# A change to a kernel

A Trainium2 kernel in raw Bass. Each change is traced through the code before it is run; then its result is given, and at the end why.

## The inputs

From the reference program:

~~~python
kernel_name = 'mk_hybrid_d1_jaxref_r8_8c02e3'
~~~

The reference program's inputs, by name, type and shape:

~~~text
L0_attn_a_x: float32 [8, 512, 128]
L0_attn_a_W_qkv: float32 [128, 384]
L0_attn_a_W_out: float32 [128, 128]
L0_attn_b_w_qkv: float32 [384, 128]
L0_attn_b_w_ky: float32 [128, 128]
L0_attn_b_w_proj: float32 [128, 128]
L0_ffn_sg_w: float32 [256, 128]
L0_ffn_su_w: float32 [256, 128]
L0_ffn_sd_w: float32 [128, 256]
L0_ffn_router_w: float32 [8, 128]
L0_ffn_routing_bias: float32 [8]
L0_ffn_wg: float32 [8, 256, 128]
L0_ffn_wu: float32 [8, 256, 128]
L0_ffn_wd: float32 [8, 128, 256]
~~~

## The kernel

This version passes the check below. Parts that the changes do not touch are left out, as marked.

~~~python
from contextlib import ExitStack
import numpy as np
import concourse.bass as bass
from concourse import mybir
F32 = mybir.dt.float32
F32R = mybir.dt.float32r
I32 = mybir.dt.int32
ALU = mybir.AluOpType
ACT = mybir.ActivationFunctionType
AX = mybir.AxisListType
B, T, D = 8, 512, 128
H, HD = 16, 8
# ... lines 13 to 51 left out
    earlier = np.triu(np.ones((128, 128)), 1)
    tables["earlier"] = np.concatenate([earlier, np.ones((128, 128))], 1)
    tables["steps"] = np.tile(np.arange(MOST) * 128, (128, 1))
    tables["before"] = np.tile(np.tril(np.ones((ROUTED, ROUTED)), -1).reshape(1, -1), (128, 1))
# ... lines 56 to 68 left out
def build(nc, x_in, ins, out):
    ctx = ExitStack()
    with ctx:
# ... lines 72 to 75 left out
        psum = ctx.enter_context(nc.psum_tensor("psum", [128, 8, 512], F32))
        def bank(n, width=512):
            return psum[:, n, 0:width]
        x_res = sb("x_res", [128, (B + 2) * TT * D])
        const = {k: sb(k, [128, w], F32R if k == "earlier" else F32) for k, w in CONSTANTS.items() if not k.startswith("rope")}
# ... lines 81 to 89 left out
        def xs(n, t=0, tiles=1):
            return x_res[:, bass.ds((n - 1) * (TT * D) + t * D, tiles * D)]
        starts = {engine: [] for engine in ("tensor", "vector", "scalar", "pool")}
        def signals(engine, prefix, passed=1.0, **steps):
# ... lines 94 to 118 left out
        class Norm:
# ... lines 120 to 152 left out
            def scalar_copy(self, a, n, frm):
                a.wait_ge(self.turned, n + 1)
                a.wait_ge(self.used, n * self.used_count - self.used_before)
                nc.scalar.copy(xT[:], bank(frm)).then_inc(self.xT_ready, 1)
# ... lines 157 to 172 left out
        tiles = lambda ap: ap.rearrange("p (t n) -> p t n", t=TT)
        A_STEPS = range(1, B + 2)
        AHEAD = 2
        def a_sums(pe, b):
            pe.wait_ge(a_feat, 2 * b)
            pe.wait_ge(a_v, b)
            for t in range(TT):
                mm = nc.tensor.matmul(bank(5, D + 1), tiles(k_feat)[:, t, :], v_ones[:, (b - 1) % 2, t, :],
                                      start=t == 0, stop=t == TT - 1)
            mm.then_inc(a_sum, 1)
        def a_numerators(pe, b):
            pe.wait_ge(a_bd, 2 * b)
            for t in range(TT):
                mm = nc.tensor.matmul(num_den(5)[:, t, 0:D + H], tiles(q_feat)[:, t, :], kv_bd,
                                      start=True, stop=True)
            mm.then_inc(a_num, 1)
        def a_output(pe, b):
# ... lines 190 to 193 left out
            for t in range(TT):
                mm = nc.tensor.transpose(tiles(bank(7))[:, t, :], o_tok[:, t, :], ident[:])
            mm.then_inc(a_oT, 1)
            pe.wait_ge(a_oTc, b)
            for t in range(TT):
                mm = nc.tensor.matmul(tiles(bank(5))[:, t, :], oT[:, t * 128:(t + 1) * 128], w["w_a"][:, 5 * D:6 * D],
# ... lines 200 to 206 left out
        def a_project_tokens(pe, n, weight):
            for t in range(TT):
                mm = nc.tensor.matmul(tiles(bank(n))[:, t, :], xT[:, t * 128:(t + 1) * 128], weight, start=True, stop=True)
# ... lines 210 to 325 left out
        def a_copy_output(a, b):
            a.wait_ge(a_oT, b)
            a.wait_ge(a_y, b - 1)
            nc.scalar.copy(oT[:], bank(7)).then_inc(a_oTc, 1)
# ... lines 330 to 335 left out
        def a_scalar_step(a, b):
            if b <= B:
                a.wait_ge(a_vm, b + 1)
                a.wait_ge(a_sum, b - 1)
                nc.scalar.copy(v_ones[:, b % 2, :, 0:D], tiles(bank(7))).then_inc(a_v, 1)
# ... lines 341 to 359 left out
        def attn_a_pool(p):
# ... lines 361 to 370 left out
                    nc.gpsimd.tensor_copy(const["earlier"][:], earlier_room).then_inc(split_low, 1)
# ... lines 372 to 377 left out
            sends = (0, 5, 8, 11, 14, 2 * ffn_1.tiles(0))
# ... lines 379 to 393 left out
        y_scattered = [sem(f"y_scattered{k}") for k in range(2)]
# ... lines 395 to 399 left out
        def marks_of(first, last):
            return r_rows[:].rearrange("p (k n) -> p k n", n=ROW)[:, first:last, D]
# ... lines 402 to 405 left out
        y_out = sb("y_out", [128, 2, 4, 128])
# ... lines 407 to 429 left out
        PAGED = {"first": 29, "middle": 25, "last": 25}
        RANKS_READ = {"first": 33, "middle": 36, "last": 28}
        ROWS = {"first": 37, "middle": 32, "last": 32}
        SOON_TABLE = 45
        LINKS = {"first": 49, "middle": 42, "last": 38}
# ... lines 435 to 452 left out
        class Experts:
            def __init__(self, name, previous, chunks, shared_first, shared_after, adds_after, led=False):
                self.previous, self.led, self.chunks = previous, led, chunks
                self.shared_first, self.shared_after, self.adds_after = shared_first, shared_after, adds_after
                self.following = NothingFollows()
                self.all_pairs, self.all_quads = (PAGES + 1) // 2, (PAGES + 3) // 4
# ... lines 459 to 461 left out
                self.first_in_rest = 7 if led else 4
                self.offset = IC * len(shared_first)
                self.scored = B - self.first_late + 3
                self.lead_from = self.all_pairs - 9
                (self.turned, self.logits, self.ranks, self.gate_up, self.quad_turned, self.h_turned, self.down,
                 self.shared_y) = (sem(f"{name}_{k}") for k in (
                     "turned", "logits", "ranks", "gate_up", "quad_turned", "h_turned", "down", "shared_y"))
                (self.hat, self.xT_ready, self.x_high, self.exp_ready, self.silu, self.quad_copied, self.h_copied,
                 self.quad_out) = (sem(f"{name}_{k}") for k in (
                     "hat", "xT_ready", "x_high", "exp_ready", "silu", "quad_copied", "h_copied", "quad_out"))
# ... lines 472 to 476 left out
                self.quads_earlier = previous.all_quads if led else 0
                self.batches_earlier = B if led else 0
                self.columns = {}
                self.items, self.down_bank, self.turn_bank_order = self.orders()
            def orders(self):
                items = [("shared", b, c) for b in self.shared_first for c in range(IC)]
                down = [("shared", b) for b in self.shared_first]
                late_turn = lambda n: [("turn", self.batch_turned(n))] if self.first_late <= self.batch_turned(n) <= B else []
                turns = [user for n in range(self.offset) for user in late_turn(n)] + [("quad", 0)]
                for j in range(self.all_pairs):
                    items.append(("pair", j))
                    if j > 1 and j % 2 == 0:
                        down.append(("quad", j // 2 - 1))
                    if j % 2 == 0 and j // 2 + 1 < self.all_quads:
                        turns.append(("quad", j // 2 + 1))
                    for b in self.shared_after.get(j, ()):
                        items += [("shared", b, c) for c in range(IC)]
                        down.append(("shared", b))
                    turns += late_turn(j + self.offset)
                down.append(("quad", self.all_quads - 1))
                return items, down, turns
            def batch_turned(self, n):
                return n + self.first_late - 1
            def wait_batch(self, eng, b):
                eng.wait_ge(self.x, b)
            def first_of(self, c):
                return 1 + sum(self.chunks[:c])
            def last_of(self, c):
                return sum(self.chunks[:c + 1])
            def chunk_ending(self, b):
                return [c for c in range(len(self.chunks)) if b <= self.last_of(c)][0]
            def tiles(self, c):
                return TT * self.chunks[c]
            def own(self, c):
                return slice((self.first_of(c) - 1) * TT, self.last_of(c) * TT)
            def kind(self, c):
                return "first" if c == 0 else "last" if c == len(self.chunks) - 1 else "middle"
            def chain_at(self, c, n):
                return sum(LINKS[self.kind(k)] for k in range(c)) + n
            def is_early(self, b):
                return b <= self.early
            def turn_room(self, b):
                return bank(4 if self.is_early(b) else 6)
            def logit_bank(self, b):
                return psum[:, 4 if self.is_early(b) else 7, 0:TT * ROUTED]
            def rank_room(self, c, first, last):
                return psum[:, 7 if c == len(self.chunks) - 1 else 4, (MOST + first) * ROUTED:(MOST + last) * ROUTED]
            def parts_of(self, b):
                at = 2 * T * (b - 1)
                if self.led and b in (5, 6):
                    return parts[:, b - 5]
                if self.led and b > 6:
                    at = 2 * T * (b - 3)
                return stacks[:, at:at + 2 * T].rearrange("p (a n) -> p a n", a=2)
            def turned_x(self, b):
                return x_rows[:, B - 1].rearrange("p t n -> p (t n)") if not self.led and self.is_early(b) else xT[:]
            def row_tile(self, b, t):
                return rows_marked[:, b - 1, t, 0:D] if self.led else x_rows[:, b - 1, t, :]
            def slot(self, n, s):
                return slots_marked[:, n % 4, s, 0:D] if self.led else slot_rows[:, n % 4, s, :]
            def pair_slots(self, j):
                return [i for i in (2 * j, 2 * j + 1) if i < PAGES]
            def quad_slots(self, n):
                return 4 * n, min(4, PAGES - 4 * n)
            def last_pair_item(self, n):
                return self.items.index(("pair", 2 * n + 1))
            def wait_read(self, v, k):
                if k < 0:
                    return
                kind, *which = self.items[k]
                if kind == "shared":
                    v.wait_ge(self.shared_y, self.shared_count(which[0]))
                else:
                    v.wait_ge(self.h_turned, which[0] + 1)
            def shared_count(self, b):
                return 1 + [c for kind, c in self.down_bank if kind == "shared"].index(b)
            def wait_down_bank(self, pe, user):
                at = self.down_bank.index(user)
                if at == 0:
                    c = len(self.chunks) - 2
                    pe.wait_ge(self.x_low, self.early)
                    pe.wait_ge(self.chain, self.chain_at(c, RANKS_READ[self.kind(c)]))
# ... lines 559 to 565 stand in the diff
                at = self.turn_bank_order.index(user)
                if at == 0:
                    return
                kind, n = self.turn_bank_order[at - 1]
                if kind == "quad":
                    pe.wait_ge(self.quad_copied, n + 1)
                else:
                    pe.wait_ge(self.x_low, n)
            def turn(self, pe, b):
                pe.wait_ge(self.hat, TT * b)
                if self.is_early(b):
                    if b > 1:
                        pe.wait_ge(self.x_low, b - 1)
                        pe.wait_ge(self.logit_ready, b - 1)
                    elif self.led:
                        self.previous.wait_sums_read(pe)
                else:
                    self.wait_turn_bank(pe, ("turn", b))
                for t in range(TT):
                    mm = nc.tensor.transpose(self.turn_room(b)[:, t * 128:(t + 1) * 128], self.row_tile(b, t), ident[:])
                mm.then_inc(self.turned, 1)
            def tensor_logits(self, pe, b):
                pe.wait_ge(loaded, 16 * len(rest_loads))
                pe.wait_ge(self.xT_ready, b)
                if self.is_early(b):
                    pe.wait_ge(self.x_low, b)
                if b > 1:
                    pe.wait_ge(self.logit_ready, b - 1)
                for t in range(TT):
                    mm = nc.tensor.matmul(self.logit_bank(b)[:, t * ROUTED:(t + 1) * ROUTED],
                                          self.turned_x(b)[:, t * 128:(t + 1) * 128], w["w_router"][:], start=True, stop=True)
                mm.then_inc(self.logits, 1)
            def tensor_ranks(self, pe, c):
                pe.wait_ge(self.chain, self.chain_at(c, CHOSEN))
                if self.led and c < len(self.chunks) - 1:
                    pe.wait_ge(self.logit_ready, self.early)
                pe.wait_ge(split_low, 1)
                earlier, ones = const["earlier"][:, 0:128], const["earlier"][:, 128:256]
                some = lambda first, last: chosen[:, first * ROUTED:last * ROUTED]
                gt = self.tiles(c)
                nc.tensor.matmul(self.rank_room(c, 0, gt), earlier, some(0, gt), start=True, stop=False, skip_group_check=True)
                for n in range(1, gt + 1):
                    mm = nc.tensor.matmul(self.rank_room(c, n, gt + 1), ones, some(0, gt + 1 - n), start=False, stop=n == gt,
                                          skip_group_check=True)
                mm.then_inc(self.ranks, 1)
            def shared_gate_up(self, pe, b, c):
                k = self.items.index(("shared", b, c))
                if c == 0:
                    pe.wait_ge(self.x_low, b)
                if k > 1:
                    pe.wait_ge(self.hidden, k - 1)
                for g in range(2):
                    for n, (wp, xp) in enumerate(PRODUCTS):
                        mm = nc.tensor.matmul(bank(2 * (k % 2) + g), w_shared[:, g, wp, c * 128:(c + 1) * 128],
                                              self.parts_of(b)[:, xp, :], start=n == 0, stop=n == 2)
                mm.then_inc(self.gate_up, 1)
            def shared_down(self, pe, b):
                k = self.items.index(("shared", b, 0))
                pe.wait_ge(self.hidden, k + IC)
                self.wait_down_bank(pe, ("shared", b))
                for t in range(TT):
                    for c in range(IC):
                        at = 2 * INNER + c * D
                        mm = nc.tensor.matmul(tiles(bank(4))[:, t, :], hidden[:, (k + c) % 8, t * 128:(t + 1) * 128],
                                              w["w_expert"][:, at:at + D], start=c == 0, stop=c == IC - 1)
                mm.then_inc(self.shared_y, 1)
            def loaded_by(self, n):
                return 16 * ((self.quads_earlier + 3 - n % 4) // 4 + n // 4 + 1)
            def quad_turn(self, pe, n):
                pe.wait_ge(x_loaded[n % 4], self.loaded_by(n))
                self.wait_turn_bank(pe, ("quad", n))
                for s in range(self.quad_slots(n)[1]):
                    mm = nc.tensor.transpose(bank(6)[:, s * 128:(s + 1) * 128], self.slot(n, s), ident[:])
                mm.then_inc(self.quad_turned, 1)
            def pair_gate_up(self, pe, j):
                k, n = self.items.index(("pair", j)), j // 2
# ... lines 642 to 668 left out
            def pair_down(self, pe, j):
# ... lines 670 to 672 left out
                for m, i in enumerate(self.pair_slots(j)):
                    for c in range(IC):
                        at = (m * IC + c) * 128
                        mm = nc.tensor.matmul(tiles(bank(4))[:, i % 4, :], hidden_turned[:, j % 2, at:at + 128],
                                              w["w_expert"][:, bass.ds(self.columns[j][m] + (2 * INNER + c * D), D)],
                                              start=c == 0, stop=c == IC - 1)
                mm.then_inc(self.down, 1)
# ... lines 680 to 696 left out
            def tensor(self, pe):
                for n in range(self.offset):
                    b, c = self.shared_first[n // IC], n % IC
                    self.shared_gate_up(pe, b, c)
                    if self.led and n == 1:
                        self.previous.finish_tensor(pe)
                    if self.led and n == 2:
                        self.previous.wait_done(pe)
                    if n == self.scored + 1:
                        self.tensor_ranks(pe, len(self.chunks) - 1)
                    if n > 0 and c == 0:
                        self.shared_down(pe, b - 1)
                    self.late_tensor(pe, n)
                self.shared_down(pe, self.shared_first[-1])
                self.quad_turn(pe, 0)
                for j in range(self.all_pairs):
                    self.pair_gate_up(pe, j)
                    if j + self.offset == self.scored + 1:
                        self.tensor_ranks(pe, len(self.chunks) - 1)
                    if j > 0:
                        self.pair_turn(pe, j - 1)
                    if j > 1:
                        self.pair_down(pe, j - 2)
                    if j % 2 == 0 and j // 2 + 1 < self.all_quads:
                        self.quad_turn(pe, j // 2 + 1)
                    for b in self.shared_after.get(j, ()):
                        self.tensor_shared(pe, b)
                    self.late_tensor(pe, j + self.offset)
                    for n in TENSOR_LEAD.get(j - self.lead_from, ()):
                        self.following.tensor_step(pe, n)
                self.pair_down(pe, self.all_pairs - 2)
                self.pair_turn(pe, self.all_pairs - 1)
                self.pair_down(pe, self.all_pairs - 1)
                for k in range(self.all_pairs - self.lead_from, LEAD_STEPS):
                    for n in TENSOR_LEAD.get(k, ()):
                        self.following.tensor_step(pe, n)
            def scalar_hat(self, a, b):
                a.wait_ge(self.bias_ready, b)
                for t in range(TT):
                    nc.scalar.activation(self.row_tile(b, t), xs(b, t), ACT.Identity, bias=f_nbias[:, t:t + 1],
                                         scale=f_rstd[:, t:t + 1]).then_inc(self.hat, 1)
            def scalar_parts(self, a, b):
                a.wait_ge(self.turned, b)
                a.wait_ge(self.logits, b - 1)
                nc.scalar.copy(self.turned_x(b), self.turn_room(b)).then_inc(self.xT_ready, 1)
                if self.led and b in (5, 6):
                    self.previous.wait_parts_stored(a)
                nc.scalar.copy(self.parts_of(b)[:, 0, :], self.turn_room(b)).then_inc(self.x_high, 1)
            def scalar_exp(self, a, c):
                first, last = self.first_of(c) - 1, self.last_of(c)
                a.wait_ge(self.logit_ready, last)
                if c > 0:
                    a.wait_ge(self.chain, self.chain_at(c - 1, 1))
                nc.scalar.activation(passed_room[:, 0:self.tiles(c) * ROUTED], logit_room[:, first * TT * ROUTED:last * TT * ROUTED],
                                     ACT.Exp, scale=-1.0).then_inc(self.exp_ready, 1)
            def shared_silu(self, a, b, c):
                k = self.items.index(("shared", b, c))
                a.wait_ge(self.gate_up, k + 1)
                if k > 1:
                    a.wait_ge(self.hidden, k - 1)
                nc.scalar.activation(silu_out[:, k % 2, :], bank(2 * (k % 2)), ACT.Silu).then_inc(self.silu, 1)
            def pair_silu(self, a, j):
                k, many = self.items.index(("pair", j)), len(self.pair_slots(j))
                a.wait_ge(self.gate_up, k + 1)
                if k > 1:
                    a.wait_ge(self.hidden, k - 1)
                first = 2 * (k % 2)
                nc.scalar.activation(silu_out[:, k % 2, 0:many * INNER].rearrange("p (m n) -> p m n", m=many),
                                     psum[:, first:first + many, 0:INNER], ACT.Silu).then_inc(self.silu, 1)
            def pair_copy(self, a, j):
                width = len(self.pair_slots(j)) * INNER
                a.wait_ge(self.h_turned, j + 1)
                if j > 1:
                    a.wait_ge(self.down, j - 1)
                nc.scalar.copy(hidden_turned[:, j % 2, 0:width], bank(5, width)).then_inc(self.h_copied, 1)
            def quad_copy(self, a, n):
                width = self.quad_slots(n)[1] * 128
                a.wait_ge(self.quad_turned, n + 1)
# ... lines 775 to 781 stand in the diff
                    a.wait_ge(y_scattered[n % 2], self.scattered_by(n - 2))
                elif n > 1:
                    a.wait_ge(y_stored[n % 2], 16 * (n // 2))
                nc.scalar.copy(y_out[:, n % 2, 0:many, :], tiles(bank(4))[:, 0:many, :]).then_inc(self.quad_out, 1)
            def quad_store(self, a, n):
                if self.led:
                    return
                first, many = self.quad_slots(n)
                a.wait_ge(self.quad_out, n + 1)
                nc.scalar.dma_start(y_sorted[first * 128:(first + many) * 128, :].rearrange("(s p) d -> p s d", p=128),
                                    y_out[:, n % 2, 0:many, :]).then_inc(y_stored[n % 2], 16)
            def scalar_shared(self, a, b):
                self.shared_silu(a, b, 0)
                self.shared_silu(a, b, 1)
            def lead_scalar(self, a, k):
                if 1 <= k <= self.early:
                    self.scalar_hat(a, k)
                if 1 <= k - 1 <= self.early:
                    self.scalar_parts(a, k - 1)
                if k in (5, 8):
                    self.scalar_exp(a, (5, 8).index(k))
            def late_scalar(self, a, n):
                if n == self.scored:
                    self.scalar_exp(a, len(self.chunks) - 1)
                if self.first_late + n <= B:
                    self.scalar_hat(a, self.first_late + n)
                if self.first_late <= self.batch_turned(n) <= B:
                    self.scalar_parts(a, self.batch_turned(n))
            def scalar(self, a):
                for n in range(self.offset):
                    self.shared_silu(a, self.shared_first[n // IC], n % IC)
                    self.late_scalar(a, n)
                self.quad_copy(a, 0)
                for j in range(self.all_pairs):
                    self.pair_silu(a, j)
                    if j > 0:
                        self.pair_copy(a, j - 1)
                    if j % 2 == 0 and j // 2 + 1 < self.all_quads:
# ... lines 820 to 825 stand in the diff
                        self.scalar_shared(a, b)
# ... lines 827 to 836 stand in the diff
            def pool_rstd(self, p, b):
                p.wait_ge(self.var_ready, b)
                nc.gpsimd.tensor_tensor(f_rstd[:], f_var_eps[:], neg_half[:], ALU.pow).then_inc(self.rstd_ready, 1)
            def send(self, p, c, first=0, last=None):
                if first == 0:
                    p.wait_ge(self.chain, self.chain_at(c, ROWS[self.kind(c)]))
                    if c == 0:
                        p.wait_ge(x_zeroed, 32)
                        if self.led:
                            p.wait_ge(marked, 1)
                gt, at = self.tiles(c), self.own(c).start
                for k in range(first, 2 * gt if last is None else min(last, 2 * gt)):
                    n, t = divmod(k, gt)
                    out, row = x_sorted, self.row_tile((at + t) // TT + 1, t % TT)
                    if self.led:
                        out, row = x_marked, rows_marked[:, (at + t) // TT, t % TT, :]
                        if k == gt:
                            self.mark_second(p, c)
                    nc.gpsimd.indirect_dma_start(
                        out=out, out_offset=bass.IndirectOffsetOnAxis(ap=rows_of[:, n, at + t:at + t + 1], axis=0),
                        in_=row, in_offset=None).then_inc(self.sent_soon if c == 0 else self.sent, 16)
                    pause(p)
            def scattered_by(self, n):
                return sum(16 * self.quad_slots(k)[1] for k in range(n % 2, n + 1, 2))
            def mark_second(self, p, c):
                if c == 0:
                    p.wait_ge(self.sent_soon, 16 * self.tiles(0))
                else:
                    p.wait_ge(self.sent, 16 * (sum(2 * self.tiles(k) for k in range(1, c)) + self.tiles(c)))
                own = self.own(c)
                nc.gpsimd.tensor_copy(marks_of(own.start, own.stop),
# ... lines 868 to 880 stand in the diff
                for n in (quads - 2, quads - 1):
                    sp.wait_ge(y_scattered[n % 2], self.scattered_by(n))
                if b > 4:
                    sp.wait_ge(self.x, b - 4)
                for n in range(2):
                    first = 1 + n * B * T + (b - 1) * T
                    sp.dma_start(fetched[:, b % 4, n], y_token[first:first + T, :].rearrange("(t p) d -> p t d", p=128)
                                 ).then_inc(z_loaded[b % 4], 16)
            def fetch_tile(self, p, b, n, t):
                at = (b - 1) * TT + t
                nc.gpsimd.indirect_dma_start(
                    out=fetched[:, b % 4, n, t, :], out_offset=None,
                    in_=y_sorted[0:pages_of(self.last_of(self.chunk_ending(b))) * 128, :],
                    in_offset=bass.IndirectOffsetOnAxis(ap=rows_of[:, n, at:at + 1], axis=0)
                    ).then_inc(rows_back[b % 4], 16)
            def wait_fetch(self, p, b):
                c = self.chunk_ending(b)
                if b == 1:
                    p.wait_ge(self.sent_soon, 16 * 2 * self.tiles(0))
                    p.wait_ge(self.sent, 16 * 2 * (TT * B - self.tiles(0)))
                if b in (self.first_of(c), self.first_in_rest):
                    quads = self.quads_earlier + (pages_of(self.last_of(c)) + 3) // 4
                    for k in range(2):
                        p.wait_ge(y_stored[k], 16 * ((quads + 1 - k) // 2))
                if b > 4:
                    p.wait_ge(self.x, b - 4)
            def fetch(self, p, b, first=0, last=2 * TT):
                if first == 0:
                    self.wait_fetch(p, b)
                for k in range(first, last):
                    self.fetch_tile(p, b, k // TT, k % TT)
                    if b <= 4:
                        pause(p)
            def late_fetch(self, p, k):
                b, k = self.first_in_rest + k // (2 * TT), k % (2 * TT)
                if b > B:
                    return
                if k == 0:
                    self.wait_fetch(p, b)
                self.fetch_tile(p, b, k // TT, k % TT)
            def lead_pool(self, p, k):
                if 1 <= k + 1 <= self.early:
                    self.pool_rstd(p, k + 1)
                if k == 15:
                    self.pool_rstd(p, self.first_late)
                if 10 <= k < 18:
                    self.send(p, 0, 3 * (k - 10), 3 * (k - 9))
                if k == 19:
                    self.pool_rstd(p, B)
                if 18 <= k:
                    self.send(p, 1, 3 * (k - 18), 3 * (k - 17))
            def pool(self, p):
                if self.led:
                    self.send(p, 1, 3 * (2 * DUS + 3 - 18))
                    self.send(p, len(self.chunks) - 1)
                    for n in range(self.all_quads):
                        self.scatter(p, n)
                else:
                    self.send(p, len(self.chunks) - 1)
                    p.wait_ge(a_sum, B + 1)
                    nc.gpsimd.memset(values[:], 0.0).then_inc(set_values, 1)
                    self.fetch(p, 1)
                    self.fetch(p, 2, 0, TT)
                    self.following.pool_step(p, -16)
                    self.fetch(p, 2, TT, 2 * TT)
                    self.fetch(p, 3, 0, TT)
                    self.following.pool_step(p, -6)
                    self.fetch(p, 3, TT, 2 * TT)
            def sync(self, sp):
                if not self.led:
                    sp.wait_ge(a_feat, 2 * (B + 1))
                for n in range(self.all_quads):
                    first, many = self.quad_slots(n)
                    if n == 0:
                        sp.wait_ge(self.sent_soon, 16 * 2 * self.tiles(0))
                    if n == self.quads_soon:
                        sp.wait_ge(self.sent, 16 * 2 * (TT * B - self.tiles(0)))
                    if n > 3:
                        sp.wait_ge(self.quad_turned, n - 3)
                        if self.led:
                            sp.wait_ge(marks_read, 2 * n - 6)
                    into, rows = (slots_marked, x_marked) if self.led else (slot_rows, x_sorted)
                    sp.dma_start(into[:, n % 4, 0:many, :],
                                 rows[first * 128:(first + many) * 128, :].rearrange("(s p) d -> p s d", p=128)
                                 ).then_inc(x_loaded[n % 4], 16)
                    if self.led and n == 14:
                        for b in range(1, self.last_of(0) + 1):
                            self.load_results(sp, b)
                if self.led:
                    for b in range(self.first_of(1), self.last_of(1) + 1):
# ... lines 971 to 979 stand in the diff
                sp.dma_start(out[(b - 1) * T:b * T, :].rearrange("(t p) d -> p t d", p=128), tiles(xs(b, 0, TT))
                             ).then_inc(stored, 16)
            def vector_stats(self, v, b):
                self.previous.wait_batch(v, b)
                for t in range(TT):
                    nc.vector.bn_stats(f_stats[:, t, :], xs(b, t)).then_inc(self.stats_done, 1)
                v.wait_ge(self.stats_done, TT * b)
                v.wait_ge(self.hat, TT * (b - 1))
                for t in range(TT):
                    nc.vector.bn_aggr(f_mean_var[:, t, :], f_stats[:, t, :]).then_inc(self.mean_done, 1)
                v.wait_ge(self.mean_done, TT * b)
                nc.vector.tensor_scalar(f_var_eps[:], f_mean_var[:, :, 1], LN_EPS, None, ALU.add).then_inc(self.var_ready, 1)
            def vector_bias(self, v, b):
                v.wait_ge(self.rstd_ready, b)
                nc.vector.scalar_tensor_tensor(f_nbias[:], f_mean_var[:, :, 0], -1.0, f_rstd[:], ALU.mult, ALU.mult
                                               ).then_inc(self.bias_ready, 1)
            def vector_low(self, v, b):
                v.wait_ge(self.x_high, b)
                part = self.parts_of(b)
                nc.vector.tensor_tensor(part[:, 1, :], self.turn_room(b), part[:, 0, :].bitcast(F32), ALU.subtract
                                        ).then_inc(self.x_low, 1)
            def rooms(self, c):
                gt = self.tiles(c)
                of = lambda room, n, k: room[:, n * MOST * k:n * MOST * k + gt * k]
                route = [by_expert(of(route_room, n, ROUTED)) for n in range(3)]
                choice = [by_expert(of(choice_room, n, ROUTED)) for n in range(2)]
                best = [of(best_room, n, 1) for n in range(6)]
                return route, choice, best
            def spread(self, c, ap):
                return ap.unsqueeze(2).broadcast_to([128, self.tiles(c), ROUTED])
            def repeated(self, c, ap):
                return ap.unsqueeze(1).broadcast_to([128, self.tiles(c), ROUTED])
            def vector_logits_of(self, v, b):
                v.wait_ge(loaded, 16 * len(rest_loads))
                v.wait_ge(self.logits, b)
                room = logit_room[:, (b - 1) * TT * ROUTED:b * TT * ROUTED]
                nc.vector.tensor_tensor(by_expert(room), by_expert(self.logit_bank(b)),
                                        w["router_bias"][:].unsqueeze(1).broadcast_to([128, TT, ROUTED]), ALU.add
                                        ).then_inc(self.logit_ready, 1)
            def vector_first(self, v, c):
                at = self.chain_at(c, 0)
                (prob, left, score), (first, _), best = self.rooms(c)
                rank = self.repeated(c, const["choice_rank"][:])
                tt = nc.vector.tensor_tensor
                v.wait_ge(self.exp_ready, c + 1)
                nc.vector.tensor_scalar(score, by_expert(passed_room[:, 0:self.tiles(c) * ROUTED]), 1.0, None, ALU.add
                                        ).then_inc(self.chain, 1)
                v.wait_ge(self.chain, at + 1)
                nc.vector.reciprocal(prob, score).then_inc(self.chain, 1)
                v.wait_ge(self.chain, at + 2)
                nc.vector.tensor_reduce(best[0], prob, AX.X, ALU.max).then_inc(self.chain, 1)
                v.wait_ge(self.chain, at + 3)
                tt(score, prob, self.spread(c, best[0]), ALU.is_equal).then_inc(self.chain, 1)
                v.wait_ge(self.chain, at + 4)
                tt(score, score, rank, ALU.mult).then_inc(self.chain, 1)
                v.wait_ge(self.chain, at + 5)
                nc.vector.tensor_reduce(best[1], score, AX.X, ALU.max).then_inc(self.chain, 1)
                v.wait_ge(self.chain, at + 6)
                tt(first, score, self.spread(c, best[1]), ALU.is_equal).then_inc(self.chain, 1)
                v.wait_ge(self.chain, at + 7)
                nc.vector.scalar_tensor_tensor(left, first, -2.0, prob, ALU.mult, ALU.add).then_inc(self.chain, 1)
            def vector_second(self, v, c):
                at = self.chain_at(c, 0)
                (_, left, score), (first, second), best = self.rooms(c)
                rank = self.repeated(c, const["choice_rank"][:])
                tt = nc.vector.tensor_tensor
                v.wait_ge(self.chain, at + 8)
                nc.vector.tensor_reduce(best[2], left, AX.X, ALU.max).then_inc(self.chain, 1)
                v.wait_ge(self.chain, at + 9)
                tt(score, left, self.spread(c, best[2]), ALU.is_equal).then_inc(self.chain, 1)
                v.wait_ge(self.chain, at + 10)
                tt(score, score, rank, ALU.mult).then_inc(self.chain, 1)
                v.wait_ge(self.chain, at + 11)
                nc.vector.tensor_reduce(best[3], score, AX.X, ALU.max).then_inc(self.chain, 1)
                v.wait_ge(self.chain, at + 12)
                tt(second, score, self.spread(c, best[3]), ALU.is_equal).then_inc(self.chain, 1)
                v.wait_ge(self.chain, at + 13)
                tt(by_expert(chosen[:, 0:self.tiles(c) * ROUTED]), first, second, ALU.add).then_inc(self.chain, 1)
# ... lines 1058 to 1069 left out
            def vector_pages(self, v, c):
                at, gt = self.chain_at(c, GATED), self.tiles(c)
# ... lines 1072 to 1112 left out
            def vector_rows(self, v, c):
                at, gt = self.chain_at(c, PAGED[self.kind(c)]), self.tiles(c)
# ... lines 1115 to 1154 left out
            def vector_experts(self, v, c):
                kind = self.kind(c)
                at, gt = self.chain_at(c, ROWS[kind]), self.tiles(c)
                tt, stt = nc.vector.tensor_tensor, nc.vector.scalar_tensor_tensor
                if kind == "first":
# ... lines 1160 to 1192 left out
            def pair_hidden(self, v, j):
# ... lines 1194 to 1196 left out
                first = 2 * (k % 2)
                halves = lambda ap: ap[:, 0:many * INNER].rearrange("p (m n) -> p m n", m=many)
                nc.vector.tensor_tensor(halves(hidden[:, k % 8, :]), psum[:, first:first + many, INNER:2 * INNER],
# ... lines 1200 to 1207 left out
            def add_choice(self, v, b, n):
                if n == 0:
                    if self.led:
# ... lines 1211 to 1230 left out
            def read_marks(self, v, n):
                many = self.quad_slots(n)[1]
# ... lines 1233 to 1278 left out
            def vector(self, v):
                late = self.first_late
                for n in range(self.offset):
# ... lines 1282 to 1285 left out
                    if self.led and n == 0:
# ... lines 1287 to 1292 left out
                for j in range(self.all_pairs):
# ... lines 1294 to 1299 left out
                    if self.led and j % 2 == 0:
# ... lines 1301 to 1309 left out
                for k in range(self.all_pairs - self.lead_from, LEAD_STEPS):
# ... lines 1311 to 1335 left out
        delta_v, delta_n = (y_out[:, k].rearrange("p s n -> p (s n)") for k in range(2))
# ... lines 1337 to 1364 left out
        SCORE_BANKS = score_banks()
        class LogAttention:
            takes_rest = True
            def __init__(self, previous):
                self.previous, self.following = previous, None
                self.all_quads = previous.all_quads
# ... lines 1371 to 1479 left out
            def turn(self, pe, b):
                self.wait_shared_bank(pe, "turn", b)
                pe.wait_ge(self.hat, TT * (b + 1))
                for t in range(TT):
                    mm = nc.tensor.transpose(tiles(bank(7))[:, t, :], x_hat[:, t, :], ident[:])
# ... lines 1485 to 1490 left out
            def project_v(self, pe, b):
                self.wait_shared_bank(pe, "v", b)
                for t in range(TT):
                    mm = nc.tensor.matmul(tiles(bank(7))[:, t, :], xTs[b % 2][:, t * 128:(t + 1) * 128], w["b_v"][:],
# ... lines 1495 to 1506 left out
            def project_out(self, pe, b):
                self.wait_shared_bank(pe, "y", b)
                pe.wait_ge(self.o_ready, b + 1)
                for t in range(TT):
                    mm = nc.tensor.matmul(tiles(bank(7))[:, t, :], oT[:, t * 128:(t + 1) * 128], w["b_proj"][:],
# ... lines 1512 to 1548 left out
            def exponential(self, a, n, u):
# ... lines 1550 to 1552 left out
                first = 2 * SCORE_BANKS["A", n, u][0]
                nc.scalar.activation(exps[:, n % RING, 2 * u:2 * u + 2, :], psum[:, first:first + 2, :], ACT.Exp, scale=SCALE
# ... lines 1555 to 1559 left out
            def split_high(self, a, name, b):
# ... lines 1561 to 1567 left out
                nc.scalar.copy(parts[:, u % 2, 0, :], q_scaled[:] if name == "qr" else bank(7)).then_inc(self.high, 1)
            def copy_xT(self, a, b):
                self.wait_made(a, "turn", b)
                nc.scalar.copy(xTs[b % 2], bank(7)).then_inc(self.xT_ready, 1)
            def copy_v(self, a, b):
# ... lines 1573 to 1576 left out
                nc.scalar.copy(v_tok[:, b % 2], tiles(bank(7))).then_inc(self.v_tok, 1)
            def normalise(self, a, b, first):
# ... lines 1579 to 1581 left out
                for t in (first, first + 1):
# ... lines 1583 to 1655 left out
            def abs_scores(self, v, m, u):
# ... lines 1657 to 1659 left out
                first = 2 * SCORE_BANKS["B", m, u][0]
                nc.vector.tensor_scalar(ring[:, m % RING, HEADS_B[u][0]:HEADS_B[u][1] + 1, :].bitcast(I32),
                                        psum[:, first:first + 2, :].bitcast(I32), 0x7FFFFFFF, None, ALU.bitwise_and
# ... lines 1663 to 1832 left out
        ffn_2 = Experts("f2", log_attn, CHUNKS_2, shared_first=tuple(range(1, B + 1)), shared_after={},
                        adds_after={23: (1,), 27: (2,), 30: (3,), 34: (4,)}, led=True)
# ... lines 1835 to 1837 left out
        def _(s):
# ... lines 1839 to 1844 left out
            for n in range(B):
# ... lines 1846 to 1848 left out
                s.dma_start(tiles(x_res[:, n * TT * D:(n + 1) * TT * D]),
# ... lines 1850 to 1899 left out
def lay_out(inputs):
# ... lines 1901 to 1906 left out
    down = with_shared(inputs["L0_ffn_sd_w"], inputs["L0_ffn_wd"])
    laid = {
# ... lines 1909 to 1915 left out
        "w_expert": np.concatenate([gate.transpose(2, 0, 1), up.transpose(2, 0, 1),
                                    down.reshape(E, D, IC, 128).transpose(3, 0, 2, 1).reshape(128, E, IC * D)],
# ... lines 1918 to 1934 left out
~~~

## The check

Each version is built for the chip and then run in the instruction-level simulator with its race detector on. The run must end, and the outputs must be finite and agree with the reference within bounds. A version can fail by a data race, a semaphore race, a deadlock, NaN or inf, wrong values, a read of memory that it has not written, or a refusal by the build. The simulator fills memory that was never written with NaN and refuses most reads of bytes that still belong to an earlier tile.

## Change 1, to the kernel above

~~~diff
--- before.py
+++ after.py
@@ -559,7 +559,7 @@
                     return
                 kind, n = self.down_bank[at - 1]
                 if kind == "quad":
-                    pe.wait_ge(self.quad_out, n + 1)
+                    pe.wait_ge(self.quad_out, self.outs(n))
                 else:
                     pe.wait_ge(self.shared_x, self.shared_count(n))
             def wait_turn_bank(self, pe, user):
@@ -775,7 +775,20 @@
                 if n > 1:
                     a.wait_ge(self.gate_up, self.last_pair_item(n - 2) + 1)
                 nc.scalar.copy(x_turned[:, n % 2, 0:width], bank(6, width)).then_inc(self.quad_copied, 1)
+            def in_halves(self, n):
+                return self.led and n >= self.all_quads - 2
+            def outs(self, n):
+                return n + 1 + (max(0, n + 3 - self.all_quads) if self.led else 0)
+            def quad_evict_half(self, a, n, half):
+                first, last = 2 * half, min(2 * half + 2, self.quad_slots(n)[1])
+                a.wait_ge(self.down, 2 * n + half + 1)
+                if half == 0:
+                    a.wait_ge(y_scattered[n % 2], self.scattered_by(n - 2))
+                nc.scalar.copy(y_out[:, n % 2, first:last, :], tiles(bank(4))[:, first:last, :]).then_inc(self.quad_out, 1)
             def quad_evict(self, a, n):
+                if self.in_halves(n):
+                    self.quad_evict_half(a, n, 1)
+                    return
                 many = self.quad_slots(n)[1]
                 a.wait_ge(self.down, 2 * n + 2)
                 if n > 1 and self.led:
@@ -820,6 +833,8 @@
                         self.quad_copy(a, j // 2 + 1)
                     if j % 2 == 1 and j > 2:
                         self.quad_evict(a, (j - 3) // 2)
+                    if j == self.all_pairs - 2 and self.led:
+                        self.quad_evict_half(a, self.all_quads - 2, 0)
                     if j % 2 == 0 and j > 3:
                         self.quad_store(a, (j - 4) // 2)
                     for b in self.shared_after.get(j, ()):
@@ -827,10 +842,14 @@
                     self.late_scalar(a, j + self.offset)
                     for n in SCALAR_LEAD.get(j - self.lead_from, ()):
                         self.following.scalar_step(a, n)
+                if self.led:
+                    self.quad_evict_half(a, self.all_quads - 1, 0)
                 self.pair_copy(a, self.all_pairs - 1)
                 self.quad_store(a, self.all_quads - 2)
                 self.quad_evict(a, self.all_quads - 1)
                 self.quad_store(a, self.all_quads - 1)
+                if self.led:
+                    self.load_results(a, B - 1)
                 for k in range(self.all_pairs - self.lead_from, LEAD_STEPS):
                     for n in SCALAR_LEAD.get(k, ()):
                         self.following.scalar_step(a, n)
@@ -868,13 +887,15 @@
                                       const["token_rows"][:, B * TT + own.start:B * TT + own.stop]).then_inc(marked, 1)
                 p.wait_ge(marked, c + 2)
             def scatter(self, p, n):
-                p.wait_ge(self.quad_out, n + 1)
+                p.wait_ge(self.quad_out, self.outs(n) - (1 if self.in_halves(n) else 0))
                 p.wait_ge(marks_read, 2 * n + 2)
                 for s in range(self.quad_slots(n)[1]):
+                    if s == 2 and self.in_halves(n):
+                        p.wait_ge(self.quad_out, self.outs(n))
                     nc.gpsimd.indirect_dma_start(
                         out=y_token, out_offset=bass.IndirectOffsetOnAxis(ap=token_of[:, n, s:s + 1], axis=0),
                         in_=y_out[:, n % 2, s, :], in_offset=None).then_inc(y_scattered[n % 2], 16)
-                    if n + 1 < self.all_quads:
+                    if n + 4 < self.all_quads:
                         pause(p)
             def load_results(self, sp, b):
                 quads = (pages_of(self.last_of(self.chunk_ending(b))) + 3) // 4
@@ -971,9 +992,10 @@
                         self.load_results(sp, b)
                     for b in range(1, self.last_of(0) + 1):
                         self.store_batch(sp, b)
+                    for b in range(self.first_of(1), self.last_of(1) + 1):
+                        self.store_batch(sp, b)
+                    self.load_results(sp, B)
                     for b in range(self.first_of(2), B + 1):
-                        self.load_results(sp, b)
-                    for b in range(self.first_of(1), B + 1):
                         self.store_batch(sp, b)
             def store_batch(self, sp, b):
                 self.wait_batch(sp, b)
~~~

### Trace

1. The diff, hunk by hunk.
 - `wait_down_bank`: the TensorE wait before a new user of bank 4 becomes `quad_out >= self.outs(n)`.
 - New helpers `in_halves`, `outs` and `quad_evict_half`. `quad_evict` on the last two led quads now does only half 1. These touch bank 4, `y_out`, `down`, `quad_out` and `y_scattered`.
 - `scalar`: half 0 of quad `all_quads - 2` at `j == all_pairs - 2`. Half 0 of the last quad comes after the loop, before the last `pair_copy`. `load_results(a, B - 1)` is issued from ScalarE.
 - `scatter`: two-stage waits on `quad_out`, and fewer `pause` calls.
 - `sync`: stores of chunk 1 move ahead of the load of batch B, and batch B-1 is no longer loaded here.

2. Sizes. `PAGES` is left out. The passing code evicts quad (j-3)//2 at odd j and only the last quad after the loop, and its wait on `down` is `down >= 2 * n + 2`. So `all_pairs` = 2 * `all_quads`. `adds_after` reaches 34, so 36 pairs and 18 quads fit, and are used below as working numbers. The relations hold for any even count.

3. Do the `quad_out` counts agree?
 - For n = 15, outs = 16 + max(0, 0) = 16.
 - For n = 16, outs = 17 + 1 = 18.
 - For n = 17, outs = 18 + 2 = 20.
 - Increments: quads 0 to 15 give 16, quad 16's halves give 17 and 18, and quad 17's halves give 19 and 20.
 - Scatter(16) waits 17, then 18 at s == 2. Scatter(17) waits 19, then 20.
 - The non-led layer has outs = n + 1, as before.
 The counts close.

4. Is `y_out` overwritten too early? Half 0 waits `y_scattered[n % 2] >= scattered_by(n - 2)`. Half 1 follows on the same ScalarE queue and writes other columns. Scatter(n) cannot add to that semaphore until half 0 has raised `quad_out`, so no foreign increment can meet the wait. If the last quad has three slots, half 1 copies 2:3, which is legal. The operands are fp32 PSUM to SBUF on ScalarE, also legal.

5. Can the new waits deadlock?
 - ScalarE at j = 34: `pair_silu(34)`, `pair_copy(33)`, then half 0 of quad 16 waits `down >= 33`. TensorE raises it in `pair_down(32)` at its own j = 34, before `pair_gate_up(35)`. That quad's bank wait is `quad_out >= 16`, raised by ScalarE at j = 33.
 - After the loop, half 0 of quad 17 waits `down >= 35`, from `pair_down(34)`, whose input `pair_copy(34)` came at j = 35. Its bank wait is 18, raised by half 1 of quad 16 at j = 35.
 - `pair_copy(35)` then waits `h_turned >= 36`. `pair_turn(35)` follows `pair_down(34)` on TensorE.
 No cycle shows in the printed waits.

6. The result loads. `lead_pool` sends 8 * 3 = 24 pieces for chunk 0, so `tiles(0)` is 12 and chunk 0 has three batches. `lead_scalar` does the second exponential at k = 8, after the parts of six batches have been issued in order, which fits chunks of 3, 3 and 2. `CHUNKS_2` itself is left out. Then `first_of(2)` = 7: batch 7 is loaded by ScalarE and batch 8 by SP, so none is lost.
 - Batch 7 uses slot 3 of `fetched` and waits `x >= 3`. Batch 8 uses slot 0 and waits `x >= 4`.
 - Moving stores 4 to 6 ahead of load 8 waits only for adds whose loads were issued earlier.
 - Both loads wait for the final scatter counts. `z_loaded[3]` takes batch 7's increments only after batch 3's were consumed.
 - A DMA from ScalarE is HWDGE and a plain copy, so it is legal.
 These changes close.

7. `pause` is left out. Dropping some calls removes no printed semaphore wait.

8. Who else uses bank 4 while half 0 reads it? Formerly `quad_evict` waited `down >= 2 * n + 2`, after both pairs of the quad, and the next quad waited for `quad_out`. Thus TensorE never wrote bank 4 during an evict. Now half 0 reads `tiles(bank(4))[:, 0:2, :]` after only the first pair, while `pair_down` of the second pair writes `tiles(bank(4))[:, i % 4, :]` for i % 4 = 2 and 3. The bytes are disjoint; the 2 KiB bank and all four quadrants are the same. The Trainium skill's PSUM page says that a TensorE write and a ScalarE read of one bank and quadrant at once raise a collision even at disjoint columns, and it asks for a guard by bank × quadrant.

9. Is quad 17 guarded? Half 0 of quad 17 stands before `pair_copy(35)` on ScalarE, whose queue is strict FIFO. `pair_down(35)` reads what `pair_copy(35)` writes, so a correct wait on `h_copied` puts the TensorE write after that copy and hence after the half evict. The exact wait is in lines 670 to 672, left out. This data dependence closes the last quad.

10. Is quad 16 guarded in the same way? ScalarE at j = 34 issues `pair_copy(33)` first and `quad_evict_half(16, 0)` afterwards. `pair_down(33)` needs `hidden_turned` from `pair_copy(33)`, which is issued before the half evict. TensorE after `pair_down(32)` runs `pair_gate_up(35)`, `pair_turn(34)` and `pair_down(33)`.
 - `pair_gate_up(35)` needs `x_turned` of quad 17, copied by ScalarE at j = 32, and score banks released by earlier hidden work.
 - `pair_turn(34)` needs the hidden values that follow `pair_silu(34)`, which precedes the half evict, and bank 5 emptied by `pair_copy(33)`.
 - `pair_down(33)` is not a first pair of a quad, and the new count 17 of `quad_out` is awaited only in `scatter`. TensorE's printed waits use 16 for quad 16 and 18 for quad 17.
 Nothing printed orders the half evict before `pair_down(33)`. The unseen lines 670 to 672 are not altered; a `quad_out` wait of 17 there would not match the old scheme, in which a quad was evicted only after both its pairs.

11. How close are they in time? The half evict starts as soon as `pair_down(32)` completes and its scatter wait is met, and reads 256 columns. TensorE meanwhile has gate, up and transpose work to do, so a prompt ScalarE finishes first. A late scatter(14), however, holds ScalarE at `y_scattered[0] >= scattered_by(14)` while TensorE continues on already satisfied inputs. The overlap is therefore possible rather than certain, and only timing separates the accesses.

12. Weighing. The counts, buffer reuse and moved loads close. The remaining fault is the unordered ScalarE read and TensorE write of PSUM bank 4 in quad 16: a bank conflict on disjoint columns. A detector that works by order and by bank should report it first; one that compares bytes or actual overlap could let it pass. The forecast is a data race, with substantial doubt on that point.

Verdict before the run: it fails with a data race (chance of passing: 45 in 100).

### Result

The version failed with a data race.

~~~text
PsumBankConflict: PSUM bank conflict (core 0): PE WRITE(psum) and the earlier Activation READ(psum) both use PSUM bank 4, partitions 0-31, and nothing orders them: the earlier instruction is Activation instruction #875 and engine PE is only synchronized with Activation instructions through #874.
Prior Instruction I-7541 : ACT TensorCopy wait:S[y_scattered0]>=512 out=[dt.float32@y_out_set:[[1024, 128], [1, 256]]] in=[dt.float32@psum_set+2048:[[4096, 128], [1, 256]]]  update:S[f2_quad_out]++1
Current Instruction I-17142 :  PE Matmult out=[dt.float32@psum_set+2304:[[4096, 128], [1, 128]]] in=[dt.float32@w_expert_set:R[PE_tmp_17140][[6912, 128], [1, 128]], dt.float32@ring_b_set+1536:[[6144, 128], [1, 128]]] start_tensor_calc=True stop_tensor_calc=False tile_size=(128, 128) tile_position=(0, 0) 
~~~

## Trying a fix

Steps 8 and 10 found it. The wait on `y_scattered0` for 512 is `scattered_by(14)`, so Activation #875 is half 0 of quad 16. PE writes `psum_set+2304`, bank 4 column 256, in `pair_down(33)`, synchronized only through #874, likely `pair_copy(33)`.

~~~diff
--- before.py
+++ after.py
@@ -828,4 +828,6 @@
                 for j in range(self.all_pairs):
                     self.pair_silu(a, j)
+                    if j == self.all_pairs - 2 and self.led:
+                        self.quad_evict_half(a, self.all_quads - 2, 0)
                     if j > 0:
                         self.pair_copy(a, j - 1)
@@ -834,6 +836,4 @@
                     if j % 2 == 1 and j > 2:
                         self.quad_evict(a, (j - 3) // 2)
-                    if j == self.all_pairs - 2 and self.led:
-                        self.quad_evict_half(a, self.all_quads - 2, 0)
                     if j % 2 == 0 and j > 3:
                         self.quad_store(a, (j - 4) // 2)
~~~

Half 0 of quad 16 now precedes `pair_copy(33)`, as quad 17's half precedes `pair_copy(35)`, so the likely `h_copied` wait of `pair_down(33)` covers the bank read. `pair_down(32)` needs only `pair_copy(32)` and `quad_out` 16, both from j = 33, so no cycle shows. The counts stay as they were. The remaining risks are a hidden dependence of scatter 14 on the later copy, and a second fault in the moved result loads. Chance of passing: 84 in 100.

The patched version passed the check.

The pass confirms the order: the half evict now precedes `pair_copy(33)`, on which `pair_down(33)` depends. The patch cures the race and keeps the halves; the patched version was not run on a chip. `pair_copy(33)` now also waits for `pair_down(32)` and scatter 14, an overlap given up. "needs only" omits `pair_turn(33)`, which precedes `pair_down(32)` on PE. The waits on `h_copied` were guessed from left-out lines.

## Why change 1 failed

The rule that decides is in the Trainium skill's PSUM page: engines are kept apart by bank × quadrant, not by bytes. Before the change, `a.wait_ge(self.down, 2 * n + 2)` held the read until both pairs were written, and the next quad's wait on `quad_out` held the following write. On a chip, the page's collision would occur whenever the two accesses overlap.

The trace in hindsight. Steps 8 and 10 decided it, and both hold. The first result settles step 12's doubt: the checker objects by bank and order, even on disjoint bytes. It also supports step 2's working figure of 18 quads, since the racing half belongs to quad `all_quads - 2`.

Step 9 rested on the left-out wait in `pair_down`, and step 6 inferred the chunk sizes without `CHUNKS_2`. Step 11's late-scatter timing was not run. The patched version keeps the moved loads and stores of step 6, the split counts of step 3 and the fewer `pause` calls, so together they passed in the simulator; none was tested alone.

To carry over. When a PSUM evict is split so that it starts before all writers of its bank have finished, check that each later TensorE write to that bank in the quadrants being read is ordered after the partial read, directly or through another wait, even where the columns are disjoint.
